# Earlier prefetch of window words and chunk destinations, an earlier chain for second windows, and a reworked tail for the last block and the remaining edge groups

A Trainium2 kernel in Tile, reviewed for correctness before it was run.

## The reference

~~~python
import numpy as np
import jax
import jax.numpy as jnp
def _softmax(x, axis=-1):
    return jax.nn.softmax(x, axis=axis)
def _gelu(x):
    return jax.nn.gelu(x, approximate=True)
def _silu(x):
    return jax.nn.silu(x)
def _sigmoid(x):
    return jax.nn.sigmoid(x)
def _layernorm(x, axis=-1, eps=1e-05):
    m = jnp.mean(x, axis=axis, keepdims=True)
    v = jnp.var(x, axis=axis, keepdims=True)
    return (x - m) / jnp.sqrt(v + eps)
def _scatter_add(tgt, idx, src, axis=0):
    return tgt.at[idx].add(src)
def _segment_sum(src, seg, n):
    return jax.ops.segment_sum(src, seg, n)
kernel_name = 'mk_gnn_preln_d1_gnn_r8_1a4c0d'
def setup_inputs(seed: int=0):
    np.random.seed(seed)
    _w = jnp.asarray
    def _rec_inputs():
        import jax
        import jax.numpy as jnp
        _gk = jax.random.key(seed)
        x = -0.0005121 + 1.001 * jax.random.normal(jax.random.fold_in(_gk, 1), (6250, 64), jnp.float32)
        _s = jax.random.randint(jax.random.fold_in(_gk, 2), (100000,), 0, 6250, jnp.int32)
        _d = jax.random.randint(jax.random.fold_in(_gk, 3), (100000,), 0, 6250, jnp.int32)
        _loop = jnp.arange(6250, dtype=jnp.int32)
        src = jnp.concatenate([_s, _d, _loop])
        dst = jnp.concatenate([_d, _s, _loop])
        _o = jnp.argsort(dst, stable=True)
        src = src[_o]
        dst = dst[_o]
        edge_attr_64 = -8.16379e-05 + 0.999858 * jax.random.normal(jax.random.fold_in(_gk, 12), (206250, 64), jnp.float32)
        return (x, src, dst, edge_attr_64)
    x, src, dst, edge_attr_64 = _rec_inputs()
    def _L0_gnn_setup():
        import jax, jax.numpy as jnp
        import numpy as np
        N_NODES = 6250
        N_EDGES = 200000
        HID = 64
        key = jax.random.key(seed)
        ks = jax.random.split(key, 8)
        node_feat = jax.random.normal(ks[0], (N_NODES, HID), dtype=jnp.float32)
        edge_feat = jax.random.normal(ks[1], (N_EDGES, HID), dtype=jnp.float32)
        src = jax.random.randint(ks[2], (N_EDGES,), 0, N_NODES, dtype=jnp.int32)
        dst = jax.random.randint(ks[3], (N_EDGES,), 0, N_NODES, dtype=jnp.int32)
        s1 = 1.0 / np.sqrt(HID)
        s2 = 1.0 / np.sqrt(2 * HID)
        W1 = jax.random.uniform(ks[4], (HID, 2 * HID), jnp.float32, -s1, s1)
        b1 = jax.random.uniform(ks[5], (2 * HID,), jnp.float32, -s1, s1)
        W2 = jax.random.uniform(ks[6], (2 * HID, HID), jnp.float32, -s2, s2)
        b2 = jax.random.uniform(ks[7], (HID,), jnp.float32, -s2, s2)
        return {'node_feat': node_feat, 'edge_feat': edge_feat, 'src': src, 'dst': dst, 'W1': W1, 'b1': b1, 'W2': W2, 'b2': b2}
    _L0_gnn_all = _L0_gnn_setup()
    _L0_gnn_in = {k: v for k, v in _L0_gnn_all.items() if k in ('W1', 'b1', 'W2', 'b2')}
    del _L0_gnn_all
    return {'x': x, 'src': src, 'dst': dst, 'edge_attr_64': edge_attr_64, 'L0_gnn_W1': _L0_gnn_in['W1'], 'L0_gnn_b1': _L0_gnn_in['b1'], 'L0_gnn_W2': _L0_gnn_in['W2'], 'L0_gnn_b2': _L0_gnn_in['b2']}
def reference(x, src, dst, edge_attr_64, L0_gnn_W1, L0_gnn_b1, L0_gnn_W2, L0_gnn_b2):
    import jax
    import jax.numpy as jnp
    def _L0_gnn_ref(node_feat, edge_feat, src, dst, W1, b1, W2, b2):
        import jax, jax.numpy as jnp
        import numpy as np
        N_NODES = 6250
        N_EDGES = 200000
        HID = 64
        msg = node_feat[src] + edge_feat
        agg = jax.ops.segment_sum(msg, dst, num_segments=node_feat.shape[0])
        h = jax.nn.relu(agg @ W1 + b1)
        return h @ W2 + b2
    h = jnp.maximum(_layernorm(x, axis=-1), 0.0)
    x = x + _L0_gnn_ref(h, edge_attr_64, src, dst, L0_gnn_W1, L0_gnn_b1, L0_gnn_W2, L0_gnn_b2)
    return x
_drawn_inputs = setup_inputs
def setup_inputs(seed=0):
    import zlib
    import numpy as np
    out = dict(_drawn_inputs(seed))
    spreads = {}
    factors = {'L0_gnn_b1': 7.07, 'L0_gnn_b2': 3.761}
    for name, (base, spread) in spreads.items():
        noise = np.random.default_rng([zlib.crc32(name.encode()), seed]).standard_normal(out[name].shape)
        drawn = base * np.exp(spread * noise) if base else spread * noise
        out[name] = jnp.asarray(drawn.astype(out[name].dtype))
    for name, factor in factors.items():
        out[name] = (out[name] * factor).astype(out[name].dtype)
    return out
~~~

## The kernel before

This version passed the check below.

Parts that the change does not touch are left out, as marked.

~~~python
import math
from contextlib import ExitStack
import concourse.bass as bass
import concourse.tile as tile
from concourse import mybir
from concourse.bass import ds
from concourse.masks import make_identity
from concourse._compat import with_exitstack
F32 = mybir.dt.float32
BF16 = mybir.dt.bfloat16
I32 = mybir.dt.int32
I16 = mybir.dt.int16
U16 = mybir.dt.uint16
F8 = mybir.dt.float8e4
F32R = mybir.dt.float32r
AF = mybir.ActivationFunctionType
OP = mybir.AluOpType
AX = mybir.AxisListType
PSUM = bass.MemoryType.PSUM
P = 128
N = 6250
E = 206250
D = 64
HID = 128
EPS = 1e-5
NP = 126
J = 8
G = -(-E // (P * J))
GN = 256
GB = 2
W = 42
CN = 42
JQ = 4
JP = 3
CT = JQ * JP
CE = CT * P
CQ = JP * P
QS = (0, 9, 20, 24)
WQ = 18
QP = 32
assert WQ <= QP and JQ * QP == 128 and QS[-1] + WQ == CN
WR = 64
WR_BITS = 6
ACOLS = N + W + WR
GP = 24
GA = G - GP
EA = GA * P * J
JL = 4
assert (E - (G - 1) * P * J) <= P * JL and J % JL == 0
HI = 49
LO_BITS = 7
DST_BITS = 13
V = 3
SLOTS = 128
K = V * HI
NX = 14
BT = 84
BN = V * BT
NW = 22
SB = 3
ST = 6
STEPS = BT // ST
FRESH = 9
SC = ST * V
TURNS = (2, 8, 12)
TURN = ((0, "k"), (1, "0"), (2, "1"), (2, "v"), (3, "p"))
SPLITS = (7, 8, 9)
CLEARS = (61, 47, 33, 19, 14)
SECOND = (10, 11, 12, 13, 13, 15)
PART = (0, 0, 8, 16, 16, 23, 30, 37, 44, HI)
CHUNKS = ((3, 3), (9, 9), (11, 13))
FIRST_CHUNKS = ((7, 7), (10, 10), (13, 13))
LAST_CHUNKS = ((3, 3), (7, 7), (10, 10), (13,))
TAKE = 0
PLACE = 3
GROUPS = (1, 7)
LAYERS = {10: 2, 6: 1}
LAST = 14
MORE = V * LAST
assert NW % 2 == 0 and MORE <= FRESH * SC
TILES = NW * BT + LAST
NWIN = TILES - NX
NS = NWIN * V
IC = -(-NWIN // P)
PC = -(-IC // 2)
FAR = 16383
NC = NS // CN
CV = CN // V
assert NC * CN == NS and BN % CN == 0 and CV * V == CN and NX == CV
RC = P // JQ
NT = -(-NC // RC)
L1 = 256
NR = GN * P * J // L1 // P
QA = 96
assert QA > GA // 2
DUMP = N + 2
A8 = 8
WS = 4
WL = 5
WE = 6
ONE = 0x38
MARK = 0x4300
EB = 36
HT = 18
R = 7 * EB
assert EB % HT == 0 and HT % ST == 0 and 32 * WS == P and 32 * WL >= K
HEAD_US = 1.7
STEP_US = 1.28
GATHER_US = 2.0
WORDS_US = 1.7
LAND_US = 4.0
NEED_P = N - 31 * GP - 6
OPENING_US = 8.0
@with_exitstack
def gnn_kernel(ctx: ExitStack, tc: tile.TileContext, x, src_t, dst_t, dst_g, edge, w1, b1, w2, b2, out):
    nc = tc.nc
    start = [b * BN - (NX * V if b > SB else 0) for b in range(NW + 1)] + [NS]
    while start[-1] < N:
        start.append(min(start[-1] + BN, N))
    NB = len(start) - 1
    pairs = [(start[b + 1] - start[b]) // 2 for b in range(NB)]
    assert max(pairs) == NP and 2 * sum(pairs) == N and start[NW] + MORE == NS
    def nodes(b):
        return start[b + 1] - start[b] + (MORE if b == NW - 1 else 0)
    def columns_of_block(b):
        return BN + (MORE if b == NW - 1 else 0)
    def block_of(n):
        b = min(n // STEPS, NW - 1)
        return b, n - b * STEPS
    consts = ctx.enter_context(tc.tile_pool(name="consts", bufs=1))
    dram = ctx.enter_context(tc.tile_pool(name="dram", bufs=1, space=bass.MemoryType.DRAM))
    ps = ctx.enter_context(tc.tile_pool(name="ps", bufs=2, space=PSUM))
    work = ctx.enter_context(tc.tile_pool(name="work", bufs=2))
    small = ctx.enter_context(tc.tile_pool(name="small", bufs=1))
    table = dram.tile([HI * P, D], F32, name="table")
    packed = dram.tile([QA * 2 * P * J, 1], I32, name="packed")
    agg = consts.tile([P, ACOLS], F32, name="sums")
    h2 = consts.tile([P, HI, 2 * D], F32R, name="h2")
    kq = consts.tile([P, 2, R, 2, 2], BF16, name="kq")
    kv = consts.tile([P, R, 2, 2], BF16, name="kv")
    late = ctx.enter_context(tc.tile_pool(name="late", bufs=1))
    pools = [tc.tile_pool(name=n, bufs=1, reuse_waits="tile") for n in ("lists", "other")]
# ... lines 143 to 145 left out
    firsts_i = small.tile([P, NR], I32, name="firsts_i")
    nc.sync.dma_start(firsts_i.unsqueeze(2), dst_g.rearrange("q h (r k) -> q (h r) k", k=L1)[:, :, 0:1])
    src = pr.tile([P, (GA + GA % 2) * J], I32, name="src")
    nc.scalar.dma_start(src, src_t[:, :(GA + GA % 2) * J])
    dstn = pr.tile([P, 2, P * J], I32, name="dstn")
    nc.sync.dma_start(dstn, dst_g)
    firstp_i = small.tile([1, GP + GA % 2], I32, name="firstp_i")
    nc.scalar.dma_start(firstp_i.rearrange("o (q h k) -> o q h k", h=2, k=1),
                        dst_g[GA // 2:G // 2, :, 0:1].unsqueeze(0))
    xl = consts.tile([P, HI, D], F32, tag="x", name="xl")
# ... lines 156 to 158 left out
    zero = small.tile([P, 1], F32, name="zero")
    nc.vector.memset(zero, 0.0)
    starts = small.tile([1, NT * RC], F32, name="starts")
    nc.vector.memset(starts, 0.0)
    ones = consts.tile([P, P], F32, name="ones")
    nc.vector.memset(ones, 1.0)
    onesb = small.tile([P, P], BF16, name="onesb")
    nc.vector.memset(onesb, 1.0)
    minus = small.tile([P, P], BF16, name="minus")
    nc.vector.memset(minus, -1.0)
    ln_one = small.tile([P, 1], F32, name="ln_one")
    nc.vector.memset(ln_one, math.log(ONE) - P * math.log(256.0))
    root = small.tile([P, 1], F32, name="root")
    nc.scalar.activation(root, zero, AF.Sqrt)
    HW = V * P
    iota_hw = small.tile([P, IC + 1], F32, name="iota_hw")
    nc.gpsimd.iota(iota_hw, pattern=[[HW, IC + 1]], base=0, channel_multiplier=0,
                   allow_small_or_imprecise_dtypes=True)
    iota_v = pr.tile([P, P], F32, name="iota_v")
    nc.gpsimd.iota(iota_v, pattern=[[V, P]], base=-HW, channel_multiplier=0,
                   allow_small_or_imprecise_dtypes=True)
    nfirst = small.tile([P, IC], F32, name="nfirst")
    nc.gpsimd.iota(nfirst, pattern=[[HW, IC]], base=0, channel_multiplier=V,
                   allow_small_or_imprecise_dtypes=True)
    shift = consts.tile([P, 2 * P], F32, name="shift")
# ... lines 184 to 186 left out
    iota = consts.tile([P, WR], F32, name="iota")
    nc.gpsimd.iota(iota, pattern=[[1, WR]], base=0, channel_multiplier=0,
                   allow_small_or_imprecise_dtypes=True)
    iota_a = consts.tile([P, A8], BF16, name="iota_a")
    nc.gpsimd.iota(iota_a, pattern=[[4, A8]], base=P, channel_multiplier=0,
                   allow_small_or_imprecise_dtypes=True)
    iota_w = consts.tile([P, WE], BF16, name="iota_w")
    nc.gpsimd.iota(iota_w, pattern=[[1, WE]], base=P, channel_multiplier=0,
                   allow_small_or_imprecise_dtypes=True)
    edge_w = small.tile([P, 4], F32, name="edge_w")
    for k, of in enumerate((1.0 - W, 0.5, WQ - 0.5)):
        nc.gpsimd.memset(edge_w[:, k:k + 1], of)
    needed = small.tile([1, GP], F32, name="needed")
    nc.gpsimd.iota(needed, pattern=[[31, GP]], base=NEED_P, channel_multiplier=0,
                   allow_small_or_imprecise_dtypes=True)
    begins_i = pr.tile([P, NC], I32, name="begins_i")
    nc.gpsimd.iota(begins_i, pattern=[[CV, NC]], base=P, channel_multiplier=-1)
    row_e = small.tile([1, JQ], F32, name="row_e")
    nc.gpsimd.iota(row_e, pattern=[[CQ, JQ]], base=0, channel_multiplier=0, allow_small_or_imprecise_dtypes=True)
    row_n = small.tile([1, RC, JQ], F32, name="row_n")
# ... lines 207 to 209 left out
    iota_q = small.tile([P, CQ], I16, name="iota_q")
    nc.gpsimd.iota(iota_q, pattern=[[CN, CQ]], base=CN - 1, channel_multiplier=0)
    select = consts.tile([P, W], F32, name="select")
# ... lines 213 to 219 left out
    below = small.tile([P, P], BF16, name="below")
    nc.gpsimd.affine_select(below, onesb, pattern=[[1, P]], compare_op=OP.is_gt, fill=0.0,
                            base=0, channel_multiplier=-1)
    srcl = pr.tile([P, 2, P, J], I32, name="srcl")
# ... lines 224 to 227 left out
    firsts = small.tile([P, NR], F32, name="firsts")
    nc.vector.tensor_copy(firsts, firsts_i)
    from_hw = pr.tile([P, NR, IC + 1], BF16, name="from_hw")
    nc.vector.tensor_tensor(from_hw, firsts.unsqueeze(2).to_broadcast([P, NR, IC + 1]),
                            iota_hw.unsqueeze(1).to_broadcast([P, NR, IC + 1]), op=OP.is_ge)
    n_hw = small.tile([P, NR], F32, name="n_hw")
    nc.vector.tensor_reduce(n_hw, from_hw, AX.X, OP.add)
    rest = small.tile([P, NR], F32, name="rest")
    nc.vector.scalar_tensor_tensor(rest, n_hw, -float(HW), firsts, op0=OP.mult, op1=OP.add)
    in_hw = pr.tile([P, NR, IC], BF16, name="in_hw")
    nc.vector.tensor_tensor(in_hw, from_hw[:, :, :IC], from_hw[:, :, 1:], op=OP.subtract)
    less = pr.tile([P, NR, P], BF16, tag="less", name="less")
    nc.vector.tensor_tensor(less, rest.unsqueeze(2).to_broadcast([P, NR, P]),
                            iota_v.unsqueeze(1).to_broadcast([P, NR, P]), op=OP.is_lt)
    pf = ps.tile([P, IC], F32, tag="po", name="pf", bufs=1)
# ... lines 243 to 245 left out
    row = small.tile([P, IC], F32, name="row")
    nc.vector.tensor_scalar(row, pf, float(P * NR - 1), 0.0, op0=OP.add, op1=OP.max)
    row_i = small.tile([P, IC], I32, name="row_i")
    nc.vector.tensor_copy(row_i, row)
    middle = small.tile([P, IC], F32, name="middle")
    nc.vector.tensor_scalar(middle, row, float(L1), float(L1 // 2), op0=OP.mult, op1=OP.add)
    nhalf = small.tile([P, IC], F32, name="nhalf")
# ... lines 253 to 256 left out
    first = small.tile([P, IC, 2], F32, name="first")
    first_i = small.tile([P, IC], I32, name="first_i")
# ... lines 259 to 272 left out
    rel = consts.tile([P, NT * RC, JQ, JP], BF16, name="rel")
    dst_p = consts.tile([P, GP, J], I32, name="dst_p")
    rel_p = dst_p.bitcast(F32)
    base_i = consts.tile([1, GP], I32, name="base_i")
    row2 = small.tile([P, GP], F32, name="row2")
    begins = small.tile([P, NC], F32, name="begins")
    starts_i = small.tile([1, NC], I32, name="starts_i")
    cols = small.tile([P, NT + 1], F32, name="cols")
    cols_i = small.tile([P, NT], I32, name="cols_i")
    known = {}
    def chunk_starts(c0, c1, tag="po", bufs=1):
        px = ps.tile([P, GN], F32, tag=tag, name="pstart", bufs=bufs)
# ... lines 285 to 294 left out
    def chunk_quarters(t0, t1):
        n = (t1 - t0) * RC
        assert n <= JP * RC
        quarters = late.tile([P, JP * RC, JQ], F32, tag="dstq", bufs=2, name="quarters")[0:1, :n]
# ... lines 299 to 301 left out
    def chunk_columns(t0, t1, tag="po", bufs=1):
        px = ps.tile([P, NT + 1], F32, tag=tag, name="pcols", bufs=bufs)
# ... lines 304 to 318 left out
    def fetch_dst(t):
        dsts[t] = late.tile([P, CQ], I32, tag="dstq", bufs=2, name="dstq")
# ... lines 321 to 327 left out
    def chunk_turn(t):
        relq = known.pop(("n", t)).rearrange("r (p k) -> r k p", k=JP)
        pt = ps.tile([P, JP, P], F32, tag="po", name="pdst", bufs=1)
# ... lines 331 to 336 left out
    bank = ps.tile([P, 512], F32, name="bank", bufs=1)
# ... lines 338 to 346 left out
    def load_chunk(u, k):
# ... lines 348 to 355 left out
        if k < n:
            feats[u][k] = work.tile([P, CT, D], F32, name="feat", bufs=4)
# ... lines 358 to 364 left out
    def chunk_hot(u):
        _, c, n, _ = units[u]
        hot_of[u] = work.tile([P, GB, CT, WQ], F32, tag="hotf", name="hotf")
# ... lines 368 to 393 left out
    def at_columns(b, a, z):
        return [(u, v, c - ring_from(b)) for u, v, c in ring_runs(b, a, z)]
    def chunk_place(u):
        b, c, n, i = units[u]
        for k in range(n):
# ... lines 399 to 406 left out
    done_at = [0] * G
    def add_sums():
        for g, pa in to_add:
            done_at[g] = max(made)
# ... lines 411 to 413 left out
    hot_g = {}
    def group_hot(g):
        n = tiles_of(g)
        hot_g[g] = spare["hotp"][g % GB]
# ... lines 418 to 487 left out
    for h in range(2):
        n = (GA + 1 - h) // 2
        pt = ps.tile([P, J, P], F32, tag="pc", name="psrc")
# ... lines 491 to 493 left out
    firstp = small.tile([1, GP], F32, name="firstp")
    nc.vector.tensor_copy(firstp, firstp_i[:, GA % 2:])
    pe = ps.tile([P, GP], F32, tag="po", name="pe", bufs=1)
# ... lines 497 to 505 left out
    identb = consts.tile([P, P], BF16, name="identb")
# ... lines 507 to 519 left out
    ring = ctx.enter_context(pools[1]).tile([P, HI, (STEPS + FRESH) * SC], F32R, name="ring")
    nc.vector.tensor_copy(identb, ident)
    w1s = consts.tile([P, HID], F32, name="w1s")
    nc.sync.dma_start(w1s[:D, :], w1)
    nc.sync.dma_start(w1s[D:, :], w1)
    w2s = consts.tile([HID, D], F32, name="w2s")
    nc.sync.dma_start(w2s, w2)
    b1s = consts.tile([HID, 1], F32, name="b1s")
    nc.sync.dma_start(b1s, b1.rearrange("(p o) -> p o", o=1))
    b2s = consts.tile([NP, D], F32, name="b2s")
    nc.sync.dma_start(b2s, b2.partition_broadcast(NP))
    src_p = consts.tile([P, GP * J], I32, name="src_p")
# ... lines 532 to 544 left out
    inside = small.tile([P, PC + 1], F32, name="inside")
    nc.vector.memset(inside, 0.0)
    words_of = {}
    def fetch_words(i0, n, p, index):
        words_of[i0] = late.tile([P, 2, SLOTS], I32, name="words", bufs=2)
        for i in range(n):
            gather(words_of[i0][:p, i, :], packed[:, :], index[i])
    def fetch_pair(i0):
        n = min(2, IC - i0)
        fetch_words(i0, n, P, [first_i[:, i:i + 1] for i in range(i0, i0 + n)])
    unpacked = {}
    def unpack(i0, n, p, base, checked):
        words = words_of.pop(i0)[:p, :n]
        code = late.tile([P, 3, 2, 2, SLOTS], I16, name="code")
        both = code[:p, 0, :, :n]
        low = words.bitcast(I16).rearrange("p i (s o) -> p i s o", o=2)[..., 0]
        node = late.tile([P, 2, SLOTS], I32, name="node")[:p, :n]
        near = late.tile([P, 2, SLOTS], I16, name="near")[:p, :n]
        upper = late.tile([P, 2, SLOTS], I16, name="upper")[:p, :n]
# ... lines 564 to 585 left out
    def turn_keys(i, p):
        code = unpacked[i]
        pk = ps.tile([P, 512], F32, tag="pv", name="pk").rearrange("s (q i k) -> s q i k", q=2, k=2)
# ... lines 589 to 592 left out
    def turn_values(i, p):
        code = unpacked.pop(i)
        pw = ps.tile([P, 512], F32, tag="po", name="pw", bufs=1)[:, :2 * P].rearrange("s (i k) -> s i k", k=2)
# ... lines 596 to 624 left out
    def unpack_pair(i0):
        n = min(2, IC - i0)
        return unpack(i0, n, P, nfirst[:, i0:i0 + n], min(P, NWIN - i0 * P) if n == 1 else P)
    SX = (SB + 1) * BT - NX
    def columns(i):
        a, z = i * P, min(i * P + P, NWIN)
        mid = min(max(SX, a), z)
        return [(u - a, v - a, u + o) for u, v, o in ((a, mid, 0), (mid, z, NX)) if u < v]
    second_n = consts.tile([1, NX], I32, name="second_n")
    second_b = small.tile([NX, 1], F32, name="second_b")
    flags = {}
    def second_ends():
        ends = small.tile([P, IC + 1], F32, name="ends")
        nc.vector.memset(ends[:, IC:], float(EA))
        nc.vector.tensor_scalar(ends[:, :IC], first[:, :, 0], float(EA), None, op0=OP.min)
        pn = ps.tile([P, IC], F32, tag="po", name="pnext", bufs=1)
        nc.tensor.matmul(pn, shift[:, P:], ends[:, :IC], start=True, stop=False)
        nc.tensor.matmul(pn, shift[:, :P], ends[:, 1:], start=False, stop=True)
        flags["ends"], flags["next"] = ends, pn
    def second_flags():
        ends, pn = flags["ends"], flags.pop("next")
        flag = small.tile([P, IC], BF16, name="flag")
        nc.vector.scalar_tensor_tensor(flag, pn, -float(SLOTS), ends[:, :IC], op0=OP.add, op1=OP.is_gt)
        flags["flag"] = flag
    def second_ranks():
        flag = flags["flag"]
        prk = ps.tile([P, IC], F32, tag="po", name="prk", bufs=1)
        nc.tensor.matmul(prk, below, flag, start=True, stop=False)
        for i in range(IC - 1):
            nc.tensor.matmul(prk[:, i + 1:], onesb, flag[:, i:i + 1].to_broadcast([P, IC - 1 - i]),
                             start=False, stop=(i == IC - 2))
        flags["rank"] = prk
    def second_picks():
        flag, ends, prk = flags["flag"], flags["ends"], flags.pop("rank")
        fl = small.tile([P, 4, IC], F32, name="fl")
        rank, one = fl[:, 0, :], fl[:, 1, :]
# ... lines 661 to 665 left out
        pick = late.tile([P, IC, NX], F32, tag="part", name="pick")
        nc.vector.tensor_tensor(pick, rank.unsqueeze(2).to_broadcast([P, IC, NX]),
                                iota[:, 1:NX + 1].unsqueeze(1).to_broadcast([P, IC, NX]), op=OP.is_equal)
        flags["pick"], flags["of"], flags["one"] = pick, of, one
    def second_words():
        pick, of, one = flags["pick"], flags["of"], flags["one"]
        pxn = ps.tile([P, 2 + NX], F32, tag="po", name="pxn", bufs=1)
        px, pn = pxn[:, :2], pxn[:, 2:]
        for i in range(IC):
            nc.tensor.matmul(px[:NX, :], pick[:, i, :], of[:, i, :], start=(i == 0), stop=(i == IC - 1))
        for i in range(IC):
            nc.tensor.matmul(pn[:1, :], one[:, i:i + 1], pick[:, i, :], start=(i == 0), stop=(i == IC - 1))
        flags["found"] = px, pn
    def second_found():
        px, pn = flags.pop("found")
        second_i = small.tile([NX, 1], I32, name="second_i")
        nc.vector.tensor_copy(second_i, px[:NX, 1:2])
        nc.vector.tensor_scalar(second_b, px[:NX, 0:1], float(V), None, op0=OP.subtract)
        nc.vector.tensor_scalar(second_n, pn[:1, :], float(DUMP), float(DUMP), op0=OP.add, op1=OP.min)
        queue.insert(0, (WORDS_US / 2, lambda: fetch_words(2 * PC, 1, NX, [second_i[:, :]])))
    RP = 4
    bad = small.tile([P, 2 + 2 * RP], F32, name="bad")
    sums_of = small.tile([P, 3], F32, name="sums_of")
    found = small.tile([1, 5], F32, name="found")
    def outside(k):
        over = ps.tile([P, 512], F32, tag="po", name="over", bufs=1)[:, :GP * J]
        nc.scalar.activation(over, rel_p.rearrange("p g j -> p (g j)"), AF.Relu, scale=1.0 if k else -1.0,
                             bias=edge_w[:, 0:1] if k else 0.0, accum_out=bad[:, k:k + 1])
    def inside_rel(n):
        part, k = divmod(n, 2)
        m = NC * CT // RP
        a = rel[:, :NC].rearrange("p c q k -> p (c q k)")[:, part * m:(part + 1) * m]
        over = ps.tile([P, 512], F32, tag="po", name="over", bufs=1)[:, :m]
        nc.scalar.activation(over, a, AF.Sign, scale=-1.0 if k else 1.0, bias=edge_w[:, 1 + k:2 + k],
                             accum_out=bad[:, 2 + n:3 + n])
    def limits():
# ... lines 702 to 704 left out
        nc.vector.tensor_tensor(needed, row2[0:1, :], needed, op=OP.is_lt)
        nc.vector.tensor_reduce(found[:, 3:4], needed, AX.X, OP.max)
        pb = ps.tile([P, 3], F32, tag="po", name="pb", bufs=1)
        nc.tensor.matmul(pb, ones, sums_of, start=True, stop=True)
        known["b"] = pb
    odd_i = small.tile([1, 1], I32, name="odd_i")
    def limits_found():
        pb = known.pop("b")
        nc.vector.tensor_scalar(found[:, 0:1], pb[:1, 0:1], 0.0, None, op0=OP.is_gt)
        nc.vector.tensor_scalar(found[:, 1:2], pb[:1, 1:2], float(EA), None, op0=OP.not_equal)
        nc.vector.tensor_scalar(found[:, 2:3], pb[:1, 2:3], 2.0 * EA, None, op0=OP.not_equal)
        nc.vector.tensor_reduce(found[:, 4:5], found[:, :4], AX.X, OP.add)
        nc.vector.tensor_copy(odd_i, found[:, 4:5])
    made = [0, 0]
    NSTEP = -(-TILES // ST)
    codes = {}
    hots = {}
    AHEAD = 2
    def encode(k):
        c, n = k * EB % R, min(EB, TILES - k * EB)
        at = work.tile([P, EB, 2, A8], BF16, name="at", bufs=1)
        of = work.tile([P, EB, 2, WE], BF16, name="of", bufs=1)
        for to, iota_k, m, key in ((at, iota_a, A8, kq[:, 0]), (of, iota_w, WE, kq[:, 1])):
            nc.vector.tensor_tensor(
                to[:, :n].rearrange("s i k (m o) -> s (i k) m o", o=2),
                iota_k.rearrange("s (m o) -> s m o", o=2).unsqueeze(1).to_broadcast([P, 2 * n, m // 2, 2]),
                key[:, c:c + n].rearrange("s i k o -> s (i k) o").unsqueeze(2).to_broadcast([P, 2 * n, m // 2, 2]),
                op=OP.is_equal)
        pairs_of = of[:, :n].rearrange("s i k (m o) -> s (i k) m o", o=2)
        nc.vector.tensor_tensor(pairs_of, pairs_of, kv[:, c:c + n].rearrange("s i k o -> s (i k) o").unsqueeze(2)
                                .to_broadcast([P, 2 * n, WE // 2, 2]), op=OP.mult)
        codes[k] = at, of
    def rows_of_tiles(j):
        if j * HT >= TILES:
            return
        at, of = codes[j * HT // EB]
        o, n = j * HT % EB, min(HT, TILES - j * HT)
        hot = work.tile([P, HT, (WS + WL) * A8], I32, name="hot")
        for k, c, m in ((0, 0, WS), (1, WS * A8, WL)):
            nc.vector.tensor_tensor(
                hot[:, :n, c:c + m * A8].rearrange("s i (w a) -> s i w a", a=A8),
                at[:, o:o + n, k].unsqueeze(2).to_broadcast([P, n, m, A8]),
                of[:, o:o + n, k, :m].unsqueeze(3).to_broadcast([P, n, m, A8]), op=OP.mult)
        hots[j] = hot.bitcast(F8)
    def count(n):
        t0, m = n * ST, min(ST, TILES - n * ST)
        hot = hots[t0 // HT]
        pc = ps.tile([P, 2, 512], F32, tag="pc", name="pc")
        for j in range(m):
            k, q = divmod(j, ST // 2)
            i = t0 % HT + j
            nc.tensor.matmul(pc[:, k, q * K:(q + 1) * K], hot[:, i, :P], hot[:, i, P:P + K],
                             start=True, stop=True)
        b, s = block_of(n)
        (_, _, c), = ring_runs(b, s * SC, s * SC + m * V)
        to = ring[:, :, c:c + m * V]
        if m == ST:
            nc.scalar.activation(to.rearrange("p h (k m) -> p h k m", k=2),
                                 pc[:, :, :ST // 2 * K].rearrange("p k (m h) -> p h k m", h=HI), AF.Copy)
        else:
            assert m <= ST // 2
            nc.scalar.activation(to, pc[:, 0, :m * K].rearrange("p (m h) -> p h m", h=HI), AF.Copy)
    def products(b, a, z):
        if a == 0:
            pvs[b] = ps.tile([P, 512], F32, tag="pv", name="pv")[:, :columns_of_block(b)]
        c = ring_from(b)
        for h in range(a, z):
            nc.tensor.matmul(pvs[b], h2[:, h, :], ring[:, h, c:c + columns_of_block(b)], start=(h == 0), stop=(h == HI - 1))
    after = consts.tile([P, HI * D], F32, tag="x", name="after")
    XB = 4
    spare = {}
    at = [0]
    def cut(n):
        at[0] += n
        assert at[0] <= HI * D
        return after[:, at[0] - n:at[0]]
    kept = [(b, min(b + XB, NW), b // XB % 2) for b in range(0, NW, XB)] + [(NW, NB, 2)]
    xs = [cut(n * 2 * D)[:NP].rearrange("p (b k d) -> p b k d", b=n, k=2) for n in (XB, XB, NB - NW)]
    xs_of = {b: xs[slot][:, b - b0] for b0, b1, slot in kept for b in range(b0, b1)}
    hids = [cut(BN)]
    spare["sum_p"] = cut(GB * W).rearrange("p (b w) -> p b w", b=GB)
    spare["by_node"] = cut(columns_of_block(NW - 1) // CN * D)
    tail = spare["by_node"][:, 3 * GB * D:3 * GB * D + NX * V]
    assert 3 * GB * D + NX * V <= columns_of_block(NW - 1) // CN * D
    hids.append(spare["by_node"][:, :BN])
    hots_p = [cut(J * W) for _ in range(GB)]
    hids.append(hots_p[0][:, :BN])
    spare["hotp"] = [a.rearrange("p (j w) -> p j w", j=J) for a in hots_p]
    SECONDS = [(SB + 1) * STEPS + FRESH + 1 + 4 * k for k in range(-(-NX // 2))]
    def add_products(b):
        pv = pvs.pop(b)
        n = nodes(b)
        for a, z, c in at_columns(b, 0, n):
            to = agg[:, start[b] + a:start[b] + z]
            if b <= SB:
                nc.vector.tensor_copy(to, pv[:, c:c + z - a])
            else:
                nc.vector.tensor_tensor(to, to, pv[:, c:c + z - a], op=OP.add)
        if b == SB:
            for a, z, c in at_columns(b, n, n + NX * V):
                nc.vector.tensor_copy(tail[:, a - n:z - n], pv[:, c:c + z - a])
    def add_seconds(k):
        n = min(2, NX - k)
        node = nc.values_load_multi_w_load_instructions(
            second_n[0:1, k:k + n], engines=[mybir.EngineType.DVE], min_val=0, max_val=DUMP,
            skip_runtime_bounds_check_because="sums of a node's number and 0, at most DUMP by a min")[1]
        for j in range(n):
            to = agg[:, ds(node[j], V)]
            nc.vector.tensor_tensor(to, to, tail[:, (k + j) * V:(k + j + 1) * V], op=OP.add)
    def residual(g):
        b0, b1, slot = kept[g]
        assert all(b in stored for k in range(g) if kept[k][2] == slot for b in range(*kept[k][:2]))
        b = b0
        while b < b1:
            z = b + 1
            while z < b1 and pairs[z] == pairs[b]:
                z += 1
            to = xs[slot][:, b - b0:z - b0]
            if pairs[b] < NP:
                nc.vector.memset(to[pairs[b] // 64 * 64:], 0.0)
            nc.sync.dma_start(to[:pairs[b]], x[start[b]:start[z], :].rearrange("(b p k) d -> p b k d", p=pairs[b], k=2))
            b = z
# ... lines 827 to 835 left out
    def mlp_hidden(b, k=0):
        n = start[b + 1] - start[b]
        made[b >= NW] = start[b + 1]
        ph = ps.tile([P, BN], F32, tag="pc" if k else "po", name="ph", bufs=2 if k else 1)
        nc.tensor.matmul(ph[:, :n], w1s, agg[:, start[b]:start[b + 1]], start=True, stop=True)
        outs[b] = hids[k]
        nc.scalar.activation(outs[b][:, :n], ph[:, :n], AF.Relu, bias=b1s)
    def mlp_product(b, k=0):
        hid = outs[b]
        po = ps.tile([P, 2, D], F32, tag="pc" if k else "po", name="po", bufs=2 if k else 1)
# ... lines 846 to 848 left out
    def mlp_add(b):
        assert b in biased
        y = xs_of[b][:pairs[b]]
        nc.vector.tensor_tensor(y, outs.pop(b)[:pairs[b]], y, op=OP.add)
    def mlp_store(b):
        stored.add(b)
        nc.sync.dma_start(out[start[b]:start[b + 1], :].rearrange("(p k) d -> p k d", k=2), xs_of[b][:pairs[b]])
    parts_of = {}
    def load_h(g):
        parts_of[g] = work.tile([P, J, D], F32, name="pfeat", bufs=4)
        n = tiles_of(g)
        rows = edge[g * P * J:g * P * J + P * n, :].rearrange("(p e j) d -> e p (j d)", e=J // n, j=n)
        for e in range(J // n):
            nc.sync.dma_start(parts_of[g][e * P * n // J:(e + 1) * P * n // J, :n].rearrange("p j d -> p (j d)"),
                              rows[e])
    queue = []
    pool = [0.0]
    def fetch_h(g):
        if g not in parts_of:
            load_h(g)
        for j in range(tiles_of(g)):
            queue.append((GATHER_US, lambda j=j: gather(
                parts_of[g][:, j, :], table[:, :], src_p[:, (g - GA) * J + j:(g - GA) * J + j + 1], OP.add)))
        queue.append((0.0, lambda: fetched.setdefault(g, pool[0])))
    fetched = {}
    def pool_until(us):
        while queue and pool[0] <= us:
            cost, f = queue.pop(0)
            pool[0] += cost
            f()
    def features_h(g):
        read_bases(g, 1)
        sum_group(g, parts_of.pop(g))
        if g + 4 < G:
            fetch_h(g + 4)
    fetch_pair(0)
    for g in range(GA, GA + 2):
        load_h(g)
    for i in range(11, IC):
        fetch_row(i)
    place(6, 3)
    chunk_starts(0, 2 * RC, "pc", 2)
    src_hi = late.tile([P, GP * J], I32, tag="part", name="src_hi")
    table_rows(src_p, src_hi)
    for f in unpack_pair(0):
        f()
    chunk_rows(0, 2 * RC)
    load(0)
    chunk_quarters(0, 2)
    chunk_columns(0, 2, "pc", 2)
    turn(0, P, columns(0))
    seek(9, 3)
    norm_scale()
    chunk_index(0, 2)
    fetch_dst(0)
    fetch_pair(2)
    for k in range(3):
        norm_h(k)
    load(1)
    for g in range(GA + 2, GA + 4):
        load_h(g)
    encode(0)
    rows_of_tiles(0)
    before = {
        1: [lambda: seek(12, 3), lambda: chunk_nodes(0)],
        2: [lambda: [fetch_h(g) for g in range(GA, GA + 4)], lambda: chunk_turn(0)],
# ... lines 915 to 922 left out
        100: [lambda: outside(0), lambda: outside(1)],
        (NW - 1) * STEPS + 8: [limits],
        (NW - 1) * STEPS + 9: [limits_found],
    }
    for k, n in enumerate(CLEARS):
        before.setdefault(n, []).append(lambda k=k: clear(k, len(CLEARS)))
    for n in range(2 * RP):
        before.setdefault(106 + 14 * n, []).append(lambda n=n: inside_rel(n))
    for k in range(3):
        before.setdefault(SPLITS[k], []).append(lambda k=k: split_upper(k))
        before.setdefault(SPLITS[k] + 1, []).append(lambda k=k: split_lower(k))
    for n, f in zip(SECOND, (second_ends, second_flags, second_ranks, second_picks, second_words, second_found)):
        before.setdefault(n, []).append(f)
    def deadline(c):
        return c // EB * EB // ST - EB // ST + AHEAD - 1
    turns = {}
    tops = {}
    def encoded(n):
        return ((n - AHEAD) * ST // EB + 2) * EB
    def unpack_later(n, f):
        fs = []
        before.setdefault(n, []).append(lambda: fs.extend(f()))
        for k in range(4):
            before.setdefault(n + k, []).append(lambda k=k: fs[k]())
    def turn_later(n, i, p, cols):
        for k, f in TURN:
            (turns if f in "kv" else tops).setdefault(n + k, []).append(
                {"k": lambda: turn_keys(i, p), "v": lambda: turn_values(i, p), "0": lambda: key_copies(i, 0, cols),
                 "1": lambda: key_copies(i, 1, cols), "p": lambda: value_powers(i, cols)}[f])
    for i in range(1, IC):
        c0, c1 = columns(i)[0][2], columns(i)[-1][2] + columns(i)[-1][1] - columns(i)[-1][0]
        n = min((n for n in range(deadline(c0) + 1 - TURN[-1][0]) if n % STEPS in TURNS and c1 - R <= encoded(n)),
                key=lambda n: (TURNS.index(n % STEPS), -n))
        if i > 1 and i % 2 == 0:
            before.setdefault(max(n - 20, 3), []).append(lambda i=i: i > 2 and queue.insert(
                0, (WORDS_US * 2, lambda: fetch_pair(i))))
            unpack_later(n - 4, lambda i=i: unpack_pair(i))
        assert n <= (NW - 1) * STEPS + 7
        turn_later(n, i, P, columns(i))
    n = 23
    assert n + TURN[-1][0] <= deadline(SX)
    unpack_later(n - 4, lambda: unpack(2 * PC, 1, NX, second_b, NX))
    turn_later(n, 2 * PC, NX, [(0, NX, SX)])
    for t in range(1, NT):
        n = 18 if t == 1 else 78 + 14 * t
        before.setdefault(n, []).append(lambda t=t: queue.insert(0, (GATHER_US, lambda: fetch_dst(t))))
        n = 33 if t == 1 else 87 + 14 * t
        before.setdefault(n, []).append(lambda t=t: chunk_nodes(t))
        before.setdefault(n + 2 + (t > 1), []).append(lambda t=t: chunk_turn(t))
    def clock(n):
        return n * HEAD_US if n < STEPS else STEPS * HEAD_US + (n - STEPS) * STEP_US
    for g in range(len(kept)):
        n = 40 + 4 * g if g < 2 else 94 if kept[g][2] == 2 else XB * g * STEPS + 8
        before.setdefault(n, []).append(lambda g=g: residual(g))
        before.setdefault(min(n + 12, NSTEP - 1), []).append(lambda g=g: add_b2(g))
    ready = []
    queued = set()
    later = {}
    def at_step(step, f, *a):
        later.setdefault(step, []).append(lambda: f(*a))
    def mlp(m, n, late):
        for k, f in zip((0, late, late + 1, late + 2), (mlp_hidden, mlp_product, mlp_add, mlp_store)):
            at_step(n + k, f, m)
    for b in range(NW):
        n = b * STEPS
        for u, at_c in zip(of_block[b], FIRST_CHUNKS if b == 0 else CHUNKS if b < NW - 1 else LAST_CHUNKS):
            at_step(n + at_c[0] - 2, chunk_hot, u)
            for c in range(units[u][2]):
                at_step(n + at_c[c], chunk_sum, u, c)
        if b < NW - 1:
            at_step(n + STEPS + TAKE, take_sums, b)
            for u in of_block[b]:
                at_step(n + STEPS + PLACE, chunk_place, u)
    h_next = GA
    def add_later(n):
        upto = h_next
        def f():
            add_sums()
            for m in range(NW + 1, NB):
                if (start[m + 1] + 30) * (E / N) <= upto * P * J and m not in queued:
                    queued.add(m)
                    ready.append(m)
        at_step(n, f)
    assert len(PART) == FRESH + 1
    for n in range(NSTEP):
        b, s = block_of(n)
        for f in tops.get(n, []) + before.get(n, []):
            f()
        count(n)
        if n % (HT // ST) == 0:
            rows_of_tiles(n // (HT // ST) + 1)
        if n % (EB // ST) == AHEAD and n // (EB // ST) * EB + EB < TILES:
            encode(n // (EB // ST) + 1)
        if b and 1 <= s < FRESH:
            products(b - 1, PART[s], PART[s + 1])
        if b and s == FRESH:
            add_products(b - 1)
            if b - 1 > SB:
                ready.append(b - 1)
        if n in SECONDS:
            k = SECONDS.index(n)
            add_seconds(2 * k)
            if 2 * k + 2 >= NX:
                ready[:0] = range(SB + 1)
        if s in LAYERS and ready:
            mlp(ready.pop(0), n, LAYERS[s])
        for f in later.pop(n, []) + turns.pop(n, []):
            f()
        if n >= 3:
            if s in GROUPS and h_next < G and fetched.get(h_next, 1e9) + LAND_US <= clock(n + 2):
                group_hot(h_next)
                at_step(n + 2, features_h, h_next)
                h_next += 1
                add_later(n + 5)
            if n == 3:
                pool[0] = clock(n - 1) + OPENING_US
            pool_until(clock(n) + LAND_US)
    pool_until(2 * NSTEP * STEP_US)
    for n in sorted(later):
        for f in later[n]:
            f()
    add_sums()
    b = NW - 1
    take_sums(b)
    ends = [m for m in range(NW + 1, NB) if m not in queued and
            (start[m + 1] + 30) * (E / N) <= h_next * P * J] + ready
    queued.update(ends)
    at = 0
    pieces = []
    for u in of_block[b]:
        pieces.append(lambda u=u: chunk_place(u))
    for m in ends:
        pieces += [lambda f=f, m=m: f(m) for f in (mlp_hidden, mlp_product)]
        pieces.append(lambda m=m: [mlp_add(m), mlp_store(m)])
    for f in pieces:
        products(b, at, min(at + 4, 44))
        at = min(at + 4, 44)
        f()
    products(b, at, 44)
    while h_next < G:
        group_hot(h_next)
        features_h(h_next)
        add_sums()
        h_next += 1
    products(b, 44, HI)
    add_products(b)
    add_sums()
    last = [b] + [m for m in range(NW, NB) if m not in queued]
    assert len(last) <= 3
    for k, m in enumerate(last):
        mlp_hidden(m, k)
    for k, m in enumerate(last):
        mlp_product(m, k)
# ... lines 1076 to 1082 left out
    with tc.If(odd > 0):
        nc.vector.memset(agg, 0.0)
        firsts_of = work.tile([P, G], F32, tag="hot", name="firsts_of")
        bases_of = work.tile([1, G], I32, tag="hot", name="bases_of")
        top = small.tile([P, 2, 2], F32, name="top")
        dst4 = [work.tile([P, P * J // 2], I32, tag="feat", bufs=4, name="dst4") for _ in range(4)]
        for k in range(4):
            nc.sync.dma_start(dst4[k], dst_g[:, k // 2, k % 2 * (P * J // 2):(k % 2 + 1) * (P * J // 2)])
        wides = [work.tile([1, G], dt, tag="hotf", name="wides") for dt in (F32, I32)]
        for which in (OP.min, OP.max):
# ... lines 1093 to 1095 left out
            diag2 = work.tile([P, P, 2], F32, tag="pfeat", bufs=4, name="diag2")
            nc.vector.tensor_tensor(diag2, ident.unsqueeze(2).to_broadcast([P, P, 2]),
                                    top[:, :, 0].unsqueeze(1).to_broadcast([P, P, 2]), op=OP.mult)
            pe2 = ps.tile([P, GN], F32, tag="po", name="pe2", bufs=1)
            nc.tensor.matmul(pe2, ones, diag2.rearrange("p q h -> p (q h)"), start=True, stop=True)
            if which == OP.min:
                nc.vector.tensor_copy(firsts_of, pe2[:, :G])
                nc.vector.tensor_scalar(bases_of, firsts_of[0:1, :], 0.0, float(N - 1), op0=OP.max, op1=OP.min)
        nc.vector.tensor_tensor(wides[0], pe2[0:1, :G], firsts_of[0:1, :], op=OP.subtract)
        nc.vector.tensor_scalar(wides[1], wides[0], float(WR), None, op0=OP.add)
        nc.vector.tensor_scalar(wides[1], wides[1], WR_BITS, None, op0=OP.arith_shift_right)
        with tc.For_i(0, G, 1) as g:
            feat = work.tile([P, J, D], F32, tag="pfeat", bufs=4, name="feat2")
            hsrc = work.tile([P, J, D], F32, tag="pfeat", bufs=4, name="hsrc")
# ... lines 1110 to 1112 left out
            index = work.tile([P, J], I32, name="index", bufs=1)
            nc.sync.dma_start(index, src_t[:, ds(g * J, J)])
            index_hi = work.tile([P, J], I32, name="index_hi", bufs=1)
            table_rows(index, index_hi)
            dst_1 = work.tile([P, J], I32, name="dst_1", bufs=1)
            nc.sync.dma_start(dst_1, dst_t[:, ds(g * J, J)])
            left = work.tile([P, J], F32, name="left", bufs=1)
# ... lines 1120 to 1125 left out
            with tc.For_i(0, more, 1) as w:
                hot = work.tile([P, J, WR], F32, tag="pfeat", bufs=4, name="hotr")
# ... lines 1128 to 1130 left out
                pr2 = ps.tile([D, WR], F32, tag="po", name="pr2", bufs=1)
# ... lines 1132 to 1143 left out
def kernel(x, src, dst, edge_attr_64, L0_gnn_W1, L0_gnn_b1, L0_gnn_W2, L0_gnn_b2):
# ... lines 1145 to 1168 left out
    args = [nc.dram_tensor(f"in_{k}", a.shape, mybir.dt.from_np(a.dtype), kind="ExternalInput").ap()
            for k, a in arrays.items()]
    args.append(nc.dram_tensor("out_y", (N, D), F32, kind="ExternalOutput").ap())
# ... lines 1172 to 1176 left out
~~~

## The change

The change takes gather latency off the step loop. The words of window pairs 2 and 4 and the destinations of chunk 1 are fetched during the opening, and the chain that finds windows needing a second tile runs at steps 6 to 11, with its fetch still queued at step 15. Near the end, two count evacuations move to the Vector engine and the last block takes edge groups at more steps. The groups that remain are interleaved with the last block's products instead of running in a loop.

~~~diff
--- before.py
+++ after.py
@@ -65,16 +65,17 @@
 TURNS = (2, 8, 12)
 TURN = ((0, "k"), (1, "0"), (2, "1"), (2, "v"), (3, "p"))
 SPLITS = (7, 8, 9)
 CLEARS = (61, 47, 33, 19, 14)
-SECOND = (10, 11, 12, 13, 13, 15)
+SECOND = (6, 7, 8, 9, 10, 11, 15)
 PART = (0, 0, 8, 16, 16, 23, 30, 37, 44, HI)
 CHUNKS = ((3, 3), (9, 9), (11, 13))
 FIRST_CHUNKS = ((7, 7), (10, 10), (13, 13))
 LAST_CHUNKS = ((3, 3), (7, 7), (10, 10), (13,))
 TAKE = 0
 PLACE = 3
 GROUPS = (1, 7)
+LAST_GROUPS = (1, 5, 9, 12)
 LAYERS = {10: 2, 6: 1}
 LAST = 14
 MORE = V * LAST
 assert NW % 2 == 0 and MORE <= FRESH * SC
@@ -681,9 +682,11 @@
         second_i = small.tile([NX, 1], I32, name="second_i")
         nc.vector.tensor_copy(second_i, px[:NX, 1:2])
         nc.vector.tensor_scalar(second_b, px[:NX, 0:1], float(V), None, op0=OP.subtract)
         nc.vector.tensor_scalar(second_n, pn[:1, :], float(DUMP), float(DUMP), op0=OP.add, op1=OP.min)
-        queue.insert(0, (WORDS_US / 2, lambda: fetch_words(2 * PC, 1, NX, [second_i[:, :]])))
+        flags["i"] = second_i
+    def second_fetch():
+        queue.insert(0, (WORDS_US / 2, lambda: fetch_words(2 * PC, 1, NX, [flags.pop("i")[:, :]])))
     RP = 4
     bad = small.tile([P, 2 + 2 * RP], F32, name="bad")
     sums_of = small.tile([P, 3], F32, name="sums_of")
     found = small.tile([1, 5], F32, name="found")
@@ -719,8 +722,9 @@
     NSTEP = -(-TILES // ST)
     codes = {}
     hots = {}
     AHEAD = 2
+    BY_VECTOR = (NSTEP - 5, NSTEP - 3)
     def encode(k):
         c, n = k * EB % R, min(EB, TILES - k * EB)
         at = work.tile([P, EB, 2, A8], BF16, name="at", bufs=1)
         of = work.tile([P, EB, 2, WE], BF16, name="of", bufs=1)
@@ -757,9 +761,12 @@
                              start=True, stop=True)
         b, s = block_of(n)
         (_, _, c), = ring_runs(b, s * SC, s * SC + m * V)
         to = ring[:, :, c:c + m * V]
-        if m == ST:
+        if m == ST and n in BY_VECTOR:
+            nc.vector.tensor_copy(to.rearrange("p h (k m) -> p h k m", k=2),
+                                  pc[:, :, :ST // 2 * K].rearrange("p k (m h) -> p h k m", h=HI))
+        elif m == ST:
             nc.scalar.activation(to.rearrange("p h (k m) -> p h k m", k=2),
                                  pc[:, :, :ST // 2 * K].rearrange("p k (m h) -> p h k m", h=HI), AF.Copy)
         else:
             assert m <= ST // 2
@@ -895,14 +902,16 @@
     chunk_rows(0, 2 * RC)
     load(0)
     chunk_quarters(0, 2)
     chunk_columns(0, 2, "pc", 2)
+    fetch_pair(2)
     turn(0, P, columns(0))
     seek(9, 3)
     norm_scale()
     chunk_index(0, 2)
     fetch_dst(0)
-    fetch_pair(2)
+    fetch_dst(1)
+    fetch_pair(4)
     for k in range(3):
         norm_h(k)
     load(1)
     for g in range(GA + 2, GA + 4):
@@ -930,9 +939,9 @@
         before.setdefault(106 + 14 * n, []).append(lambda n=n: inside_rel(n))
     for k in range(3):
         before.setdefault(SPLITS[k], []).append(lambda k=k: split_upper(k))
         before.setdefault(SPLITS[k] + 1, []).append(lambda k=k: split_lower(k))
-    for n, f in zip(SECOND, (second_ends, second_flags, second_ranks, second_picks, second_words, second_found)):
+    for n, f in zip(SECOND, (second_ends, second_flags, second_ranks, second_picks, second_words, second_found, second_fetch)):
         before.setdefault(n, []).append(f)
     def deadline(c):
         return c // EB * EB // ST - EB // ST + AHEAD - 1
     turns = {}
@@ -953,9 +962,9 @@
         c0, c1 = columns(i)[0][2], columns(i)[-1][2] + columns(i)[-1][1] - columns(i)[-1][0]
         n = min((n for n in range(deadline(c0) + 1 - TURN[-1][0]) if n % STEPS in TURNS and c1 - R <= encoded(n)),
                 key=lambda n: (TURNS.index(n % STEPS), -n))
         if i > 1 and i % 2 == 0:
-            before.setdefault(max(n - 20, 3), []).append(lambda i=i: i > 2 and queue.insert(
+            before.setdefault(max(n - 20, 3), []).append(lambda i=i: i > 4 and queue.insert(
                 0, (WORDS_US * 2, lambda: fetch_pair(i))))
             unpack_later(n - 4, lambda i=i: unpack_pair(i))
         assert n <= (NW - 1) * STEPS + 7
         turn_later(n, i, P, columns(i))
@@ -963,10 +972,10 @@
     assert n + TURN[-1][0] <= deadline(SX)
     unpack_later(n - 4, lambda: unpack(2 * PC, 1, NX, second_b, NX))
     turn_later(n, 2 * PC, NX, [(0, NX, SX)])
     for t in range(1, NT):
-        n = 18 if t == 1 else 78 + 14 * t
-        before.setdefault(n, []).append(lambda t=t: queue.insert(0, (GATHER_US, lambda: fetch_dst(t))))
+        n = 78 + 14 * t
+        before.setdefault(n, []).append(lambda t=t: t > 1 and queue.insert(0, (GATHER_US, lambda: fetch_dst(t))))
         n = 33 if t == 1 else 87 + 14 * t
         before.setdefault(n, []).append(lambda t=t: chunk_nodes(t))
         before.setdefault(n + 2 + (t > 1), []).append(lambda t=t: chunk_turn(t))
     def clock(n):
@@ -1028,9 +1037,9 @@
             mlp(ready.pop(0), n, LAYERS[s])
         for f in later.pop(n, []) + turns.pop(n, []):
             f()
         if n >= 3:
-            if s in GROUPS and h_next < G and fetched.get(h_next, 1e9) + LAND_US <= clock(n + 2):
+            if s in (GROUPS if b < NW - 1 else LAST_GROUPS) and h_next < G and fetched.get(h_next, 1e9) + LAND_US <= clock(n + 2):
                 group_hot(h_next)
                 at_step(n + 2, features_h, h_next)
                 h_next += 1
                 add_later(n + 5)
@@ -1047,27 +1056,30 @@
     ends = [m for m in range(NW + 1, NB) if m not in queued and
             (start[m + 1] + 30) * (E / N) <= h_next * P * J] + ready
     queued.update(ends)
     at = 0
-    pieces = []
-    for u in of_block[b]:
-        pieces.append(lambda u=u: chunk_place(u))
+    pieces = [lambda u=u: chunk_place(u) for u in of_block[b]]
     for m in ends:
         pieces += [lambda f=f, m=m: f(m) for f in (mlp_hidden, mlp_product)]
         pieces.append(lambda m=m: [mlp_add(m), mlp_store(m)])
+    rest = range(h_next, G)
+    for g in rest[:GB]:
+        group_hot(g)
+    def last_group(g):
+        add_sums()
+        if g >= h_next + GB:
+            group_hot(g)
+        features_h(g)
+    pieces += [lambda g=g: last_group(g) for g in rest]
+    n = -(-HI // (len(pieces) + 1))
     for f in pieces:
-        products(b, at, min(at + 4, 44))
-        at = min(at + 4, 44)
+        products(b, at, min(at + n, HI))
+        at = min(at + n, HI)
         f()
-    products(b, at, 44)
-    while h_next < G:
-        group_hot(h_next)
-        features_h(h_next)
-        add_sums()
-        h_next += 1
-    products(b, 44, HI)
+    products(b, at, HI)
+    add_sums()
+    h_next = G
     add_products(b)
-    add_sums()
     last = [b] + [m for m in range(NW, NB) if m not in queued]
     assert len(last) <= 3
     for k, m in enumerate(last):
         mlp_hidden(m, k)
~~~

## The check

The check is the build for the chip, then a run in the instruction-level simulator with its race detector on. The run must end, and the outputs must be finite and agree with the reference within bounds. The ways it can end:

A. it passes
B. a data race: two accesses to the same memory (SBUF, PSUM or DRAM) that nothing orders, a PSUM bank conflict among them
C. a semaphore race: a wait that different increments can meet, or an increment or clear that is not ordered with a wait and can change what the wait sees
D. deadlock or hang: instructions wait on each other for ever, whether the build finds the cycle, the simulator stops, or the run times out
E. NaN or inf turns up in an output or on the way
F. wrong values: finite, but they differ from the reference by more than the check allows
G. a read of memory that was never written or still holds another tile's data, or an access out of bounds
H. the build refuses the kernel: no space, an operand or instruction that the hardware rules do not allow, or a check of the builder such as low-precision accumulation
I. the chip stops the program with an error

## The review, before the run

**Least trusted: the `words` slots.** `words_of[i0] = late.tile([P, 2, SLOTS], I32, name="words", bufs=2)` is unchanged, so there are two slots. A slot comes back only after every reader in `unpack` has run.

The order of `words` tiles is now pair 0, pair 2, pair 4, the second windows (key 2*PC = 16), then pair 6. Pair 0 is unpacked in the opening, so pairs 2 and 4 fill both slots before step 0.

The unpack steps follow from the scheduling code:
- **Pair 2.** `columns(2)` gives c0 = 256 and c1 = 336 + 62 = 398. `deadline(256)` is 42 - 6 + 1 = 37, so n ≤ 34. The test c1 - R = 146 <= `encoded(n)` rejects 16 (144) and admits 22, 26 and 30. The key prefers n % 14 == 2, so n = 30 and the unpack is at steps 26 to 29.
- **Pair 4.** c0 = 526 and c1 = 654. `deadline` is 79, so n ≤ 76, and n = 72 is chosen. The unpack is at 68. Its fetch was queued at step 52 before; it is now in the opening.
- **Second windows.** n = 23, the fetch is queued at step 15, and `unpack(2 * PC, 1, NX, second_b, NX)` is at steps 19 to 22.

The second windows' gather therefore needs a third `words` slot. The earliest release is pair 2's, which needs pair 2's unpack to run.

That unpack writes `code`, `node`, `near` and `upper`. All are in `late` with one buffer each, and the second windows' instances of these tags come first in code order (19 before 26). Tiles of one tag are first written in that order. Pair 2's instances must therefore wait for the second windows' instances to be written and released.

The cycle is: second words → slot of pair 2 → unpack of pair 2 → `code`/`node` of the second windows → second words. Pair 4 offers no way out, because its unpack comes later still. Reordering other ready work cannot break the cycle, since every edge is a slot, a tag's code order or a data dependence. The turns also take `pk` from tag "pv" in the same order.

In the old version pair 4 was fetched at 52, so pair 2 and the second windows held the two slots and both drained.

**`dstq` slots.** `fetch_dst(1)` in the opening follows `chunk_index(0, 2)`. The tag has two buffers: `dsts[0]` is read from step 1, and `quarters` should be consumed by `chunk_columns`, whose body is only partly shown. `dsts[1]` then stays until step 35. A later `quarters` can take the other slot. No cycle was found.

**Second chain at 6 to 11.** `pnext`, `prk` and `pxn` each take the single "po" buffer, and none needs a later one to drain. `pick` shares tag "part" with at least `src_hi`, whose work is in the opening. If the split functions also use it, their readers do not depend on `pick`. `flags["i"]` is set at step 11 and popped after 15.

The open point is whether every column of `first` is placed before step 6. `seek(12, 3)` is at step 1, and the placing lines are not shown.

**`BY_VECTOR`.** Steps 306 and 308 are full (step 310 holds the two-tile remainder). The Vector copy reads fp32 PSUM and writes `ring` with the same [P, 49, 2, 9] pattern as the activation. VectorE can read PSUM, and Tile orders the accesses by bank. Safe.

**PSUM count.** `bank` 1, "pc" 2 × 2, "pv" 2, "po" 1, making eight banks. Unchanged.

**Tail.** `n` is the ceiling of HI over the number of pieces plus one, and the final `products(b, at, HI)` covers the rest, so each h is multiplied once with start at 0 and stop at 48. `last_group` calls `add_sums` before it rebuilds a `hotp` buffer at distance GB. `h_next = G` is set only after the pieces have run. `rest` shadows a small tile that is not used later in the code shown. Safe.

**Numerics.** The arithmetic is the same; only its order and one engine change.

Chances: A 8, B 1, C 1, D 84, E 1, F 1, G 2, H 2, I 0 (percent).
Forecast: D.

## The result

The version deadlocked.

~~~text
DeadlockException: Deadlock detected!
Tile words_896 (needed by I-899, InstDMACopy from kernel.py::256) is waiting for a slot of tag 'words' (without tag= or offset=, a tile's tag is its name) of pool 'late' (bufs=2); all of that tag's slots are held by words_398, words_435.
Tile feat_1087 (needed by I-1088, InstDMACopy from kernel.py::359) is waiting for a slot of tag 'feat' (without tag= or offset=, a tile's tag is its name) of pool 'work' (bufs=4); all of that tag's slots are held by feat_821, feat_835, feat_934, feat_948.
If the tiles on a line above must be live at the same time, raise bufs= for their tag or give some of them another tag.
  line 1184, in kernel: with tile.TileContext(nc) as tc:
~~~

## The repair

A later version passed the same check. Against the failing version:

~~~diff
--- before.py
+++ after.py
@@ -904,19 +904,18 @@
     chunk_quarters(0, 2)
     chunk_columns(0, 2, "pc", 2)
     fetch_pair(2)
     turn(0, P, columns(0))
     seek(9, 3)
     norm_scale()
     chunk_index(0, 2)
     fetch_dst(0)
     fetch_dst(1)
-    fetch_pair(4)
     for k in range(3):
         norm_h(k)
     load(1)
     for g in range(GA + 2, GA + 4):
         load_h(g)
     encode(0)
     rows_of_tiles(0)
     before = {
         1: [lambda: seek(12, 3), lambda: chunk_nodes(0)],
@@ -957,19 +956,19 @@
         for k, f in TURN:
             (turns if f in "kv" else tops).setdefault(n + k, []).append(
                 {"k": lambda: turn_keys(i, p), "v": lambda: turn_values(i, p), "0": lambda: key_copies(i, 0, cols),
                  "1": lambda: key_copies(i, 1, cols), "p": lambda: value_powers(i, cols)}[f])
     for i in range(1, IC):
         c0, c1 = columns(i)[0][2], columns(i)[-1][2] + columns(i)[-1][1] - columns(i)[-1][0]
         n = min((n for n in range(deadline(c0) + 1 - TURN[-1][0]) if n % STEPS in TURNS and c1 - R <= encoded(n)),
                 key=lambda n: (TURNS.index(n % STEPS), -n))
         if i > 1 and i % 2 == 0:
-            before.setdefault(max(n - 20, 3), []).append(lambda i=i: i > 4 and queue.insert(
+            before.setdefault(max(n - 20, 3), []).append(lambda i=i: i > 2 and queue.insert(
                 0, (WORDS_US * 2, lambda: fetch_pair(i))))
             unpack_later(n - 4, lambda i=i: unpack_pair(i))
         assert n <= (NW - 1) * STEPS + 7
         turn_later(n, i, P, columns(i))
     n = 23
     assert n + TURN[-1][0] <= deadline(SX)
     unpack_later(n - 4, lambda: unpack(2 * PC, 1, NX, second_b, NX))
     turn_later(n, 2 * PC, NX, [(0, NX, SX)])
     for t in range(1, NT):
~~~

## Which parts matter

Each of these was run through the same check:

- only the part of the repair at lines 966 to 966 (from `before.setdefault(max(n - 20, 3), []).append(lambda i=i: i > 4 and que`) of the failing version: passed the check

## Why

The fault is one move in the change. `fetch_pair(4)` went into the opening, and the later fetch of that pair was switched off by `lambda i=i: i > 4 and queue.insert(`. The tag it uses kept two slots: `words_of[i0] = late.tile([P, 2, SLOTS], I32, name="words", bufs=2)`. The slot of a tile that `unpack` reads comes back after `unpack` has read it.

**Order of the `words` tiles.** In code order they are pair 0, pair 2 and pair 4 in the opening, then the second windows, which `second_fetch` queues at step 15. Pair 0 is unpacked in the opening by `for f in unpack_pair(0):`, so its slot returns. Pairs 2 and 4 then fill both slots. By this reading, the holders `words_398` and `words_435` are pairs 2 and 4, and the waiter `words_896` is the second windows' tile. Holders come first in code order, waiter after.

**Order of the readers.** It is not the order of the fetches.
- The second windows have `n = 23`, so they are unpacked from step 19.
- Pair 2 has c0 = 256 and c1 = 398. The deadline and the ring test leave n = 22, 26 or 30, and the key picks 30, so its unpack starts at step 26.
- Pair 4 has c0 = 526 and c1 = 654, which gives n = 72 and an unpack from step 68.

**The cycle.** `unpack` makes `code`, `node`, `near` and `upper` in `late`, which has `bufs=1`. Tiles of one tag are first written in code order, so pair 2's set must wait for the second windows' set to be written and released. The second windows' set needs `words_896`. That tile needs the slot of pair 2 or pair 4, and either slot needs that pair's unpack. Nothing outside the circle can free a slot.

In the version before, pair 4 was queued at step 52. Pair 2 and the second windows held the two slots, and the windows' unpack at 19 and pair 2's at 26 drained them.

**The repair.** The run with only the line-966 part decides: `i > 2` in place of `i > 4` passed alone. With that line, `fetch_pair(4)` runs twice, once in the opening and once from the queue at step 52. The second call overwrites `words_of[4]` before step 68, so the opening's tile has no reader. It can be released after its gathers, and the second windows can take that slot.

This breaks the cycle rather than hiding it from the check, at the price of a pair of gathers whose result nobody uses. Deleting `fetch_pair(4)` from the opening removes those gathers and gives back the old order. Deleting it while keeping `i > 4` would leave `words_of.pop(i0)` without an entry for pair 4 (not run).

The other parts of the change stayed in both passing versions: the earlier second chain, `fetch_dst(1)`, the Vector copies, `LAST_GROUPS` and the new tail. None of them had to be undone to end this deadlock.

**Not settled.** The message also names `feat_1087`, waiting for four held `feat` tiles. Parts of the code that loads and sums them are left out, so the way they hang on the cycle cannot be traced. No line for `feat` was changed, and the one-line run passed, so that wait needed no cure of its own. The body of `unpack` after its tiles is left out too. Raising `bufs` of `words` to 3 would follow the tool's hint, but it is not run, and its room in SBUF is not shown.

## On a chip

The build stops with `DeadlockException`, so no program reaches a chip. If the same order were enforced by semaphores, the second windows' gather would wait for a slot whose reader waits for that gather, and the kernel would hang. The Trainium skill's page "Debugging Trainium Hangs" names an unsatisfiable set of dependencies or semaphore waits as a cause of kernel hangs; the rest is from the code and the tool message.

## The review in hindsight

The review was right in letter and cause: it named the tag, the waiting tile and the cycle. The deciding step compared two orders, fetches (2, 4, second windows) and unpacks (second windows at 19, pair 2 at 26, pair 4 at 68). It worked the step numbers out from `deadline`, `encoded` and the sort key. It then closed the cycle with "All are in `late` with one buffer each, and the second windows' instances of these tags come first in code order (19 before 26)". Without that step, pair 2 might seem able to drain early, since its words are already on hand.

It also checked why the version before did not stall, which isolated the move of pair 4 from the other edits.

The `feat` tag, which the tool lists as a second waiter, is not discussed. The one-line run shows that it needed no separate fix, so the forecast lost nothing by it.

## What to carry to other kernels

When a prefetch moves earlier, list the tiles of its tag in the new order of fetching and, beside it, the order in which they are read, then count how many are live at once against `bufs`. If a tile fetched late is read before tiles fetched early, check whether the early ones can be read without it; single-buffered scratch tiles shared by the readers tie the reads to code order. A tile that is fetched again before it is read has no reader, so its slot can come free: a passing run after such an edit may still carry wasted transfers.
